# Ring loads of the adjacency for the middle pairs split into one DMA and one semaphore per unit

A Trainium2 kernel in raw Bass, reviewed for correctness before it was run.

## The reference

~~~python
import numpy as np
import jax
import jax.numpy as jnp
def _softmax(x, axis=-1):
    return jax.nn.softmax(x, axis=axis)
def _gelu(x):
    return jax.nn.gelu(x, approximate=True)
def _silu(x):
    return jax.nn.silu(x)
def _sigmoid(x):
    return jax.nn.sigmoid(x)
def _layernorm(x, axis=-1, eps=1e-05):
    m = jnp.mean(x, axis=axis, keepdims=True)
    v = jnp.var(x, axis=axis, keepdims=True)
    return (x - m) / jnp.sqrt(v + eps)
def _scatter_add(tgt, idx, src, axis=0):
    return tgt.at[idx].add(src)
def _segment_sum(src, seg, n):
    return jax.ops.segment_sum(src, seg, n)
kernel_name = 'mk_adj_preln_d1_adj_r2_0b76ef'
def setup_inputs(seed: int=0):
    np.random.seed(seed)
    _w = jnp.asarray
    def _rec_inputs():
        import jax
        import jax.numpy as jnp
        _gk = jax.random.key(seed)
        x = -0.0005207 + 1.001 * jax.random.normal(jax.random.fold_in(_gk, 1), (4096, 128), jnp.float32)
        _w = (1.0 + jnp.arange(4096, dtype=jnp.float32)) ** (-0.5)
        _w = _w / _w.mean()
        _pij = jnp.clip(0.00195312 * _w[:, None] * _w[None, :], 0.0, 1.0)
        _a = jax.random.uniform(jax.random.fold_in(_gk, 2), (4096, 4096)) < _pij
        adj = _a.astype(jnp.int32)
        return (x, adj)
    x, adj = _rec_inputs()
    def _L0_gnn_setup():
        import jax, jax.numpy as jnp
        import numpy as np
        N, IN_DIM, OUT_DIM = (4096, 128, 128)
        NEG_INF = -1000000000.0
        key = jax.random.key(seed)
        k1, k2, k3, k4 = jax.random.split(key, 4)
        X = jax.random.normal(k1, (N, IN_DIM), dtype=jnp.float32)
        A = jax.random.randint(k2, (N, N), 0, 2).astype(jnp.int32)
        W_fc = jax.random.normal(k3, (IN_DIM, OUT_DIM), dtype=jnp.float32) * (1.0 / np.sqrt(IN_DIM))
        b_fc = jnp.zeros((OUT_DIM,), dtype=jnp.float32)
        w_att = jax.random.normal(k4, (2 * OUT_DIM,), dtype=jnp.float32) * (1.0 / np.sqrt(2 * OUT_DIM))
        b_att = jnp.zeros((), dtype=jnp.float32)
        return {'X': X, 'A': A, 'W_fc': W_fc, 'b_fc': b_fc, 'w_att': w_att, 'b_att': b_att}
    _L0_gnn_all = _L0_gnn_setup()
    _L0_gnn_in = {k: v for k, v in _L0_gnn_all.items() if k in ('W_fc', 'b_fc', 'w_att', 'b_att')}
    del _L0_gnn_all
    return {'x': x, 'adj': adj, 'L0_gnn_W_fc': _L0_gnn_in['W_fc'], 'L0_gnn_b_fc': _L0_gnn_in['b_fc'], 'L0_gnn_w_att': _L0_gnn_in['w_att'], 'L0_gnn_b_att': _L0_gnn_in['b_att']}
def reference(x, adj, L0_gnn_W_fc, L0_gnn_b_fc, L0_gnn_w_att, L0_gnn_b_att):
    import jax
    import jax.numpy as jnp
    def _L0_gnn_ref(X, A, W_fc, b_fc, w_att, b_att):
        import jax, jax.numpy as jnp
        import numpy as np
        N, IN_DIM, OUT_DIM = (4096, 128, 128)
        NEG_INF = -1000000000.0
        H = X @ W_fc + b_fc
        d = H.shape[1]
        s_src = H @ w_att[:d]
        s_dst = H @ w_att[d:]
        scores = s_src[:, None] + s_dst[None, :] + b_att
        scores = jnp.where(A > 0, scores, jnp.float32(NEG_INF))
        alpha = jax.nn.softmax(scores, axis=1)
        return alpha @ H
    h = jnp.maximum(_layernorm(x, axis=-1), 0.0)
    x = x + _L0_gnn_ref(h, adj, L0_gnn_W_fc, L0_gnn_b_fc, L0_gnn_w_att, L0_gnn_b_att)
    return x
_drawn_inputs = setup_inputs
def setup_inputs(seed=0):
    import zlib
    import numpy as np
    out = dict(_drawn_inputs(seed))
    spreads = {'L0_gnn_b_fc': (0.0, 0.1)}
    factors = {}
    for name, (base, spread) in spreads.items():
        noise = np.random.default_rng([zlib.crc32(name.encode()), seed]).standard_normal(out[name].shape)
        drawn = base * np.exp(spread * noise) if base else spread * noise
        out[name] = jnp.asarray(drawn.astype(out[name].dtype))
    for name, factor in factors.items():
        out[name] = (out[name] * factor).astype(out[name].dtype)
    return out
~~~

## The kernel before

This version passed the check below.

Parts that the change does not touch are left out, as marked.

~~~python
from contextlib import ExitStack
import concourse.bass as bass
from concourse import mybir
P = 128
BLOCK = 512
ALU = mybir.AluOpType
ACT = mybir.ActivationFunctionType
BF16 = mybir.dt.bfloat16
F32 = mybir.dt.float32
F32R = mybir.dt.float32r
I32 = mybir.dt.int32
AX_X = mybir.AxisListType.X
RMAX = bass.bass_isa.ReduceOp.max
NEG_INF = -1.0e9
EPS = 1.0e-5
TINY = 1.0e-30
MAX_SPREAD = 60.0
LOWEST_SCORE = -9.0e8
HALF_NORM = 5.7
HIGH_BITS = -4096
STEEP = 1000.0
GROUPS = [(0, 4), (4, 3), (7, 1)]
RING = 4
MASKS = 6
STAGES = [(0, 4), (4, 8), (8, 16), (16, 32)]
SPANS = [(0, 8), (8, 16), (16, 32)]
def units_of(tiles):
    out = []
    for g, (_, width) in enumerate(GROUPS):
        step = 4 if width == 1 else 1
        out += [(g, t, step) for t in range(0, tiles, step)]
    return out
def gnn_kernel(nc, x, adj_0, adj_1, adj_2, adj, w_fc, w_fc_t_and_a, b_a_b_att, out):
    N, D = x.shape
    T = N // P
    BLOCKS = N // BLOCK
    PER = BLOCK // P
    CHUNKS = T // PER
    STAGE_OF = [next(k for k, (t0, t1) in enumerate(STAGES) if t0 <= t < t1) for t in range(T)]
    adj_g = [adj_0, adj_1, adj_2]
    UNITS = units_of(T)
    FIRST = [min(n for n, u in enumerate(UNITS) if u[0] == g) for g in range(len(GROUPS))]
    COUNT = [sum(u[0] == g for u in UNITS) for g in range(len(GROUPS))]
    LAST = len(UNITS) - 1
    LAST_PAIR = LAST // 2
    LAST_GROUP = len(GROUPS) - 1
    SPLITS = [(0, 1), (1, 2), (2, 4)] + [(t, t + PER) for t in range(PER, T, PER)]
    assert D == P and all(c % 4 == 0 for c in COUNT)
    def split_of(t):
        return next(i for i, (t0, t1) in enumerate(SPLITS) if t0 <= t < t1)
    SHARED = [n for n, u in enumerate(UNITS) if 20 <= n < LAST and n - FIRST[u[0]] >= 4]
    def shared_before(n):
        return sum(m < n for m in SHARED)
    def banks_before(g):
        return sum(w for _, w in GROUPS[:g])
    def fours_before(g):
        return FIRST[g] // 4
    with ExitStack() as ctx:
        def sb(name, shape, dt):
            return ctx.enter_context(nc.sbuf_tensor(name, shape, dt))
        def sem(name):
            return ctx.enter_context(nc.semaphore(name))
        ring = sb("ring", [P, RING, 8 * BLOCK], I32)
        mask = sb("mask", [P, MASKS, 4 * BLOCK], F32R)
        mask_16 = mask[:].rearrange("p m n -> p (m n)").bitcast(BF16).rearrange("p (m n two) -> p m n two", m=MASKS, two=2)
        x_sb = sb("x_sb", [P, T, D], F32)
        relu = sb("relu", [P, T, D], F32)
        high = sb("high", [P, T, D], F32R)
        low = sb("low", [P, T, D], F32R)
        weighted = sb("weighted", [P, 2, PER * D], F32)
        high_bits = sb("high_bits", [P, 2, PER * D], I32)
        row_sum = weighted[:, 0, :].rearrange("p (t d) -> p t d", t=PER)
        ones_over_n = weighted[:, 1, 0:P]
        sums_T = sb("sums_T", [P, 4, BLOCK], F32)
        den_rows = sb("den_rows", [P, BLOCK], F32)
        w_cols = sb("w_cols", [P, T, 32], BF16)
        pick = sb("pick", [P, 4], F32)
        half_steep = sb("half_steep", [P, 1], F32)
        ones_col = sb("ones_col", [P, 1], F32)
        w_sb = sb("w_sb", [P, D], F32)
        w_T_and_a = sb("w_T_and_a", [P, D + 2], F32)
        w_T = w_T_and_a[:, 0:D]
        a_cols = w_T_and_a[:, D:D + 2]
        a_wide = sb("a_wide", [P, 2, P], F32)
        v_rows = sb("v_rows", [P, 2, D], F32)
        product = sb("product", [P, D], F32)
        line = sb("line", [1, 3 * D + 1], F32)
        lines = sb("lines", [P, 3 * D + 1], F32)
        b_row = lines[:, 0:D]
        a_row = lines[:, D:3 * D].rearrange("p (c d) -> p c d", c=2)
        b_att_col = lines[:, 3 * D:3 * D + 1]
        ident = sb("ident", [P, P], F32)
        ones_row = sb("ones_row", [1, P], F32)
        mean_wide = sb("mean_wide", [P, P], F32)
        mean_H = sb("mean_H", [P, D], F32)
        stats = sb("stats", [P, T, 6], F32)
        neg_mean = sb("neg_mean", [P, T], F32)
        mean_diff = sb("mean_diff", [P, T], F32)
        var = sb("var", [P, T], F32)
        rstd = sb("rstd", [P, T], F32)
        minus_half_var = sb("minus_half_var", [P, T], F32)
        newton = sb("newton", [P, T], F32)
        seed = sb("seed", [P, T], I32)
        d_dot = sb("d_dot", [P, T], F32)
        d_raw = sb("d_raw", [P, T], F32)
        w_j = sb("w_j", [P, T], F32)
        w_rest = sb("w_rest", [P, T], F32)
        w_over_std = sb("w_over_std", [P, T], F32)
        dst_square = sb("dst_square", [P, 1], F32)
        minus_bound = sb("minus_bound", [P, 1], F32)
        den = sb("den", [P, 16], F32)
        is_empty = sb("is_empty", [P, len(GROUPS), 16], F32)
        inv_den = sb("inv_den", [P, 16], F32)
        neg_min = sb("neg_min", [P, 1], F32)
        neg_min_all = sb("neg_min_all", [P, 1], F32)
        ab_prod = a_wide[:]
        b_logits = sb("b_logits", [P, 2], F32)
        v_square = sb("v_square", [P, 1], F32)
        fits = sb("fits", [P, 2], F32)
        flag = sb("flag", [P, 1], I32)
        wide = ring[:].rearrange("p r n -> p (r n)")[:, 0:4 * N].rearrange("p (b j) -> p b j", j=N)
        gen_adj = wide[:, 0, :]
        gen_d = wide[:, 1, :].bitcast(F32)
        gen_score = wide[:, 2, :].bitcast(F32)
        gen_prob = wide[:, 3, :].bitcast(F32)
        d_logit = sb("d_logit", [P, T], F32)
        s_logit = sb("s_logit", [P, T], F32)
        gen_x = mean_wide
        gen_sums_T = sums_T[:, 0, 0:P]
        gen_neg_max = sb("gen_neg_max", [P, 1], F32)
        gen_sum = sb("gen_sum", [P, 1], F32)
        gen_inv_sum = sb("gen_inv_sum", [P, 1], F32)
        d_scratch = nc.dram_tensor("d_scratch", [P, T], F32)
        bank = ctx.enter_context(nc.psum_tensor("bank", [P, 8, BLOCK], F32))
        DEN_BANK, OUT_BANK, SMALL_BANK = 4, 5, 7
        ps_v = bank[:, 5, 0:2 * D]
        ps_lines = bank[:, 6, 0:3 * D + 1]
        ps_mean = bank[:, 7, P:2 * P]
        ps_mean_H = bank[:, 7, 2 * P:3 * P]
        ps_transposed = [bank[:, i, :] for i in range(2)]
        ps_gen_sums = bank[:, 2, 0:P]
        ps_gen = bank[:, 3, 0:D]
        w_T_and_a_landed = sem("w_T_and_a_landed")
        w_landed = sem("w_landed")
        line_landed = sem("line_landed")
        x_landed = [sem(f"x_landed{k}") for k in range(len(STAGES))]
        first_landed = [sem(f"first_landed{i}") for i in range(2)]
        pair_landed = [sem(f"pair_landed{c}") for c in range(RING)]
        next_to_last_landed = sem("next_to_last_landed")
        last_landed = [sem(f"last_landed{i}") for i in range(4)]
        cleared = sem("cleared")
        half_steep_ready = sem("half_steep_ready")
        ones_ready = sem("ones_ready")
        pick_set = sem("pick_set")
        constants_ready = sem("constants_ready")
        a_wide_ready = sem("a_wide_ready")
        v_in_psum = sem("v_in_psum")
        vector_chain = sem("vector_chain")
        pool_chain = sem("pool_chain")
        means_ready = sem("means_ready")
        late_means_ready = sem("late_means_ready")
        squares_ready = sem("squares_ready")
        relu_ready = sem("relu_ready")
        v_rows_ready = sem("v_rows_ready")
        lines_in_psum = sem("lines_in_psum")
        lines_ready = sem("lines_ready")
        d_ready = sem("d_ready")
        w_ready = sem("w_ready")
        w_over_std_ready = sem("w_over_std_ready")
        w_cols_ready = sem("w_cols_ready")
        weighted_ready = sem("weighted_ready")
        high_bits_ready = sem("high_bits_ready")
        high_ready = sem("high_ready")
        low_ready = sem("low_ready")
        masks_ready = sem("masks_ready")
        last_blocks_ready = sem("last_blocks_ready")
        last_masks_ready = sem("last_masks_ready")
        sums_done = sem("sums_done")
        sums_copied = sem("sums_copied")
        fours_done = sem("fours_done")
        den_rows_ready = sem("den_rows_ready")
        den_in_psum = sem("den_in_psum")
        den_read = sem("den_read")
        products_done = sem("products_done")
        results_ready = sem("results_ready")
        last_results_ready = sem("last_results_ready")
        row_sum_ready = sem("row_sum_ready")
        mean_in_psum = sem("mean_in_psum")
        mean_wide_ready = sem("mean_wide_ready")
        mean_H_in_psum = sem("mean_H_in_psum")
        neg_min_ready = sem("neg_min_ready")
        neg_min_all_ready = sem("neg_min_all_ready")
        path_chosen = sem("path_chosen")
        out_stored = sem("out_stored")
        gen_d_ready = sem("gen_d_ready")
        gen_d_stored = sem("gen_d_stored")
        gen_d_landed = sem("gen_d_landed")
        gen_rows_landed = sem("gen_rows_landed")
        gen_tile_free = sem("gen_tile_free")
        gen_setup = sem("gen_setup")
        gen_relu_ready = sem("gen_relu_ready")
        gen_chain = sem("gen_chain")
        gen_scores_ready = sem("gen_scores_ready")
        gen_probs_ready = sem("gen_probs_ready")
        gen_transposed = sem("gen_transposed")
        gen_probs_T_ready = sem("gen_probs_T_ready")
        gen_products = sem("gen_products")
        gen_sums_T_ready = sem("gen_sums_T_ready")
        gen_out_in_psum = sem("gen_out_in_psum")
        gen_result_ready = sem("gen_result_ready")
        gen_out_stored = sem("gen_out_stored")
        x_v = x.rearrange("(p t) d -> p t d", p=P)
        out_v = out.rearrange("(p t) d -> p t d", p=P)
        adj_v = adj.rearrange("(p t) j -> p t j", p=P)
        def unit_landed(engine, n):
            pair = n // 2
            if pair == 0:
                engine.wait_ge(first_landed[n], 16)
            elif n == LAST - 1:
                engine.wait_ge(next_to_last_landed, 16)
            else:
                engine.wait_ge(pair_landed[pair % RING], 16 * (pair // RING + (pair % RING > 0)))
        block = ctx.enter_context(nc.Block())
        @block.sync
        def _(sp):
            def slot_free(pair):
                after = 2 * (pair - RING) + 2
                sp.wait_ge(masks_ready, after)
                if shared_before(after) > 0:
                    sp.wait_ge(last_blocks_ready, shared_before(after))
            def load_x(k):
                tiles = slice(*STAGES[k])
                sp.dma_start(x_sb[:, tiles, :], x_v[:, tiles, :]).then_inc(x_landed[k], 16)
            load_x(0)
            load_x(1)
            for i in range(2):
                half = slice(i * 4 * BLOCK, (i + 1) * 4 * BLOCK)
                sp.dma_start(ring[:, 0, half], adj_g[0][0][:, half]).then_inc(first_landed[i], 16)
            load_x(2)
            for pair in range(1, LAST_PAIR):
                g, t0, step = UNITS[2 * pair]
                cols = 2 * step * GROUPS[g][1] * BLOCK
                if pair >= RING:
                    slot_free(pair)
                sp.dma_start(ring[:, pair % RING, 0:cols], adj_g[g][t0 // (2 * step)]).then_inc(pair_landed[pair % RING], 16)
                if pair == 2:
                    load_x(3)
            slot_free(LAST_PAIR)
            sp.dma_start(ring[:, LAST_PAIR % RING, 0:4 * BLOCK], adj_g[2][3][:, 0:4 * BLOCK]).then_inc(next_to_last_landed, 16)
            for i in range(PER):
                cols = slice((PER + i) * BLOCK, (PER + i + 1) * BLOCK)
                sp.dma_start(ring[:, LAST_PAIR % RING, cols], adj_g[2][3][:, cols]).then_inc(last_landed[i], 16)
            for k in range(BLOCKS - 1):
                sp.wait_ge(results_ready, k + 1)
                rows = slice(k * PER, (k + 1) * PER)
                sp.dma_start(out_v[:, rows, :], x_sb[:, rows, :]).then_inc(out_stored, 16)
            for m in range(1, PER, 2):
                row = (BLOCKS - 1) * PER + m
                sp.wait_ge(last_results_ready, m + 1)
                sp.dma_start(out_v[:, row, :], x_sb[:, row, :]).then_inc(out_stored, 16)
            sp.wait_ge(path_chosen, 1)
            general = sp.value_load(flag[0:1, 0:1], min_val=0, max_val=1)
            with sp.If(general != 0):
                sp.wait_ge(gen_d_ready, 1)
                sp.dma_start(d_scratch.ap(), d_logit[:]).then_inc(gen_d_stored, 16)
                sp.wait_ge(gen_d_stored, 16)
                sp.dma_start(gen_d, d_scratch.ap().rearrange("p t -> (p t)").partition_broadcast(P)).then_inc(gen_d_landed, 16)
                sp.wait_ge(out_stored, 16 * (BLOCKS - 1 + PER))
                with sp.Fori(0, T) as s:
                    sp.wait_ge(gen_tile_free, s + 1)
                    sp.dma_start(gen_adj, adj_v[:, bass.ds(s, 1), :].rearrange("p o j -> p (o j)")).then_inc(gen_rows_landed, 16)
                    sp.dma_start(gen_x[:], x_v[:, bass.ds(s, 1), :].rearrange("p o d -> p (o d)")).then_inc(gen_rows_landed, 16)
                    sp.wait_ge(gen_result_ready, s + 1)
                    sp.dma_start(out_v[:, bass.ds(s, 1), :].rearrange("p o d -> p (o d)"), gen_x[:]).then_inc(gen_out_stored, 16)
                    sp.wait_ge(gen_out_stored, s * 16 + 16)
                    sp.sem_inc(gen_tile_free, 1)
            sp.end_ifs()
        @block.gpsimd
        def _(pool):
            nc.gpsimd.memset(ones_row[:], 1.0).then_inc(ones_ready, 1)
            nc.gpsimd.memset(half_steep[:], -0.5 * STEEP).then_inc(half_steep_ready, 1)
            nc.gpsimd.memset(ident[:], 0.0).then_inc(cleared, 1)
            nc.gpsimd.memset(pick[:], 0.0).then_inc(cleared, 1)
            nc.gpsimd.memset(ones_col[:], 1.0).then_inc(cleared, 1)
            nc.gpsimd.memset(w_cols[:].rearrange("p t c -> p (t c)").bitcast(F32), 0.0).then_inc(cleared, 1)
            pool.wait_ge(w_T_and_a_landed, 16)
            nc.gpsimd.tensor_copy(a_wide[:], a_cols.unsqueeze(2).to_broadcast([P, 2, P])).then_inc(a_wide_ready, 1)
            pool.wait_ge(a_wide_ready, 1)
            pool.wait_ge(cleared, 4)
            for q in range(4):
                nc.gpsimd.memset(pick[32 * q:32 * q + 32, q:q + 1], 1.0).then_inc(pick_set, 1)
            pool.wait_ge(pick_set, 4)
            nc.gpsimd.affine_select(out=ident[:], in_=ident[:], compare_op=ALU.not_equal, fill=1.0, base=0,
                                    pattern=[[-1, P]], channel_multiplier=1).then_inc(constants_ready, 1)
            for k, (t0, t1) in enumerate(STAGES):
                tiles = slice(t0, t1)
                pool.wait_ge(w_ready, k + 1)
                nc.gpsimd.tensor_copy(w_cols[:, tiles, 0], w_j[:, tiles]).then_inc(pool_chain, 1)
                pool.wait_ge(pool_chain, 3 * k + 1)
                nc.gpsimd.tensor_tensor(w_rest[:, tiles], w_j[:, tiles], w_cols[:, tiles, 0], ALU.subtract).then_inc(pool_chain, 1)
                pool.wait_ge(pool_chain, 3 * k + 2)
                nc.gpsimd.tensor_copy(w_cols[:, tiles, 1], w_rest[:, tiles]).then_inc(pool_chain, 1)
                pool.wait_ge(pool_chain, 3 * k + 3)
                nc.gpsimd.tensor_tensor(w_cols[:, tiles, 2], w_rest[:, tiles], w_cols[:, tiles, 1], ALU.subtract).then_inc(w_cols_ready, 1)
            pool.wait_ge(neg_min_ready, 1)
            nc.gpsimd.partition_all_reduce(neg_min_all[:], neg_min[:], P, RMAX).then_inc(neg_min_all_ready, 1)
        @block.scalar
        def _(act):
            act.dma_start(w_T_and_a[:], w_fc_t_and_a).then_inc(w_T_and_a_landed, 16)
            act.dma_start(line[:], b_a_b_att.unsqueeze(0)).then_inc(line_landed, 16)
            act.dma_start(w_sb[:], w_fc).then_inc(w_landed, 16)
            def weigh(u):
                t0, t1 = SPLITS[u]
                if u >= 2:
                    act.wait_ge(low_ready, u - 1)
                for t in range(t0, t1):
                    at = slice((t - t0) * D, (t - t0 + 1) * D)
                    last = nc.scalar.activation(weighted[:, u % 2, at], relu[:, t, :], ACT.Copy, scale=w_over_std[:, t:t + 1])
                last.then_inc(weighted_ready, 1)
            def take_high(u):
                t0, t1 = SPLITS[u]
                act.wait_ge(high_bits_ready, u + 1)
                nc.scalar.copy(high[:, t0:t1, :].rearrange("p t d -> p (t d)"),
                               high_bits[:, u % 2, 0:(t1 - t0) * D].bitcast(F32)).then_inc(high_ready, 1)
            def relu_tiles(t0, t1):
                for t in range(t0, t1):
                    nc.scalar.activation(relu[:, t, :], x_sb[:, t, :], ACT.Relu, bias=neg_mean[:, t:t + 1]).then_inc(relu_ready, 1)
            LATE = SPANS[1][0]
            def late_means(t0, t1):
                if t0 in (SPANS[1][0], SPANS[2][0]):
                    act.wait_ge(x_landed[STAGE_OF[t0]], 16)
                for t in range(t0, t1):
                    nc.scalar.activation(low[:, t, :], x_sb[:, t, :], ACT.Copy, scale=-1.0 / D,
                                         accum_out=neg_mean[:, t:t + 1]).then_inc(late_means_ready, 1)
            def late_squares(t0, t1):
                for t in range(t0, t1):
                    act.wait_ge(late_means_ready, t - LATE + 1)
                    nc.scalar.activation(high[:, t, :], x_sb[:, t, :], ACT.Square, bias=neg_mean[:, t:t + 1],
                                         accum_out=var[:, t:t + 1]).then_inc(squares_ready, 1)
            def row_weights_of(k):
                tiles = slice(*STAGES[k])
                act.wait_ge(d_ready, k + 1)
                nc.scalar.activation(w_j[:, tiles], d_raw[:, tiles], ACT.Exp, bias=minus_bound[:]).then_inc(w_ready, 1)
            act.wait_ge(means_ready, 1)
            relu_tiles(0, 4)
            act.wait_ge(v_in_psum, 1)
            nc.scalar.copy(v_rows[:].rearrange("p c d -> p (c d)"), ps_v).then_inc(v_rows_ready, 1)
            relu_tiles(4, 8)
            row_weights_of(0)
            act.wait_ge(w_over_std_ready, 1)
            weigh(0)
            weigh(1)
            take_high(0)
            weigh(2)
            take_high(1)
            late_means(8, 12)
            take_high(2)
            late_means(12, 16)
            row_weights_of(1)
            late_squares(8, 12)
            act.wait_ge(w_over_std_ready, 2)
            weigh(3)
            late_squares(12, 16)
            take_high(3)
            relu_tiles(8, 16)
            act.wait_ge(lines_in_psum, 1)
            nc.scalar.copy(lines[:], ps_lines).then_inc(lines_ready, 1)
            late_means(16, 24)
            row_weights_of(2)
            late_means(24, 27)
            act.wait_ge(w_over_std_ready, 3)
            weigh(4)
            weigh(5)
            take_high(4)
            take_high(5)
            late_means(27, 32)
            late_squares(16, 32)
            relu_tiles(16, 32)
            row_weights_of(3)
            act.wait_ge(w_over_std_ready, 4)
            for u in range(6, 10):
                weigh(u)
                if u > 6:
                    take_high(u - 1)
            take_high(9)
            def copy_den(g):
                act.wait_ge(fours_done, (FIRST[g] + COUNT[g]) // 4)
                if g > 0:
                    act.wait_ge(den_in_psum, g)
                nc.scalar.copy(den_rows[:], bank[:, DEN_BANK, :]).then_inc(den_rows_ready, 1)
            def last_block(n):
                g, _, step = UNITS[n]
                cols = step * GROUPS[g][1] * BLOCK
                end = (n % 2 + 1) * cols
                unit_landed(act, n)
                act.wait_ge(fours_done, (n - MASKS) // 4 + 1)
                nc.scalar.activation(mask[:, n % MASKS, cols - BLOCK:cols], ring[:, n // 2 % RING, end - BLOCK:end], ACT.Sigmoid,
                                     bias=half_steep[:], scale=STEEP).then_inc(last_blocks_ready, 1)
            act.wait_ge(half_steep_ready, 1)
# ... lines 400 to 433 left out
        def _(dve):
# ... lines 435 to 439 left out
            def mask_unit(n):
                g, _, step = UNITS[n]
                cols = step * GROUPS[g][1] * BLOCK
                begin = n % 2 * cols
                if n in SHARED:
                    cols -= BLOCK
                unit_landed(dve, n)
                if n >= MASKS:
                    dve.wait_ge(fours_done, (n - MASKS) // 4 + 1)
                nc.vector.tensor_scalar(mask[:, n % MASKS, 0:cols], ring[:, n // 2 % RING, begin:begin + cols], 0.0, None,
                                        ALU.is_gt).then_inc(masks_ready, 1)
            def mask_quarter(n, i):
                if i == 0:
                    unit_landed(dve, n)
                    if n >= MASKS:
                        dve.wait_ge(fours_done, (n - MASKS) // 4 + 1)
                cols = slice(i * BLOCK, (i + 1) * BLOCK)
                last = nc.vector.tensor_scalar(mask[:, n % MASKS, cols], ring[:, n // 2 % RING, (n % 2 * 4 + i) * BLOCK:(n % 2 * 4 + i + 1) * BLOCK],
                                               0.0, None, ALU.is_gt)
                if i == 3:
# ... lines 460 to 470 left out
            def sum_of_halves():
                tiles = slice(*SPANS[0])
                return nc.vector.tensor_tensor(neg_mean[:, tiles], stats[:, tiles, 4], stats[:, tiles, 1], ALU.add)
            def negative_mean():
                tiles = slice(*SPANS[0])
                return nc.vector.tensor_scalar(neg_mean[:, tiles], neg_mean[:, tiles], -0.5, None, ALU.mult)
            def deviations(k, between):
                tiles = slice(*SPANS[k])
                def step(ins, i):
                    chain[0] += 1
                    ins.then_inc(vector_chain, 1)
                    between(i)
                    dve.wait_ge(vector_chain, chain[0])
                if k == 0:
# ... lines 485 to 488 left out
                    link(nc.vector.tensor_scalar(var[:, tiles], var[:, tiles], 1.0 / D, EPS, ALU.mult, ALU.add))
                    step(nc.vector.tensor_tensor(var[:, tiles], var[:, tiles], mean_diff[:, tiles], ALU.add), 0)
                else:
                    dve.wait_ge(squares_ready, tiles.stop - SPANS[1][0])
                    step(nc.vector.tensor_scalar(var[:, tiles], var[:, tiles], 1.0 / D, EPS, ALU.mult, ALU.add), 0)
                nc.vector.tensor_scalar(minus_half_var[:, tiles], var[:, tiles], -0.5, None, ALU.mult)
                step(nc.vector.tensor_scalar(seed[:, tiles], var[:, tiles].bitcast(I32), 1, None, ALU.logical_shift_right), 1)
                step(nc.vector.tensor_scalar(rstd[:, tiles].bitcast(I32), seed[:, tiles], -1.0, float(0x5F3759DF), ALU.mult, ALU.add), 2)
                for i in range(3, 12, 3):
                    step(nc.vector.tensor_tensor(newton[:, tiles], rstd[:, tiles], rstd[:, tiles], ALU.mult), i)
                    step(nc.vector.tensor_tensor(newton[:, tiles], newton[:, tiles], minus_half_var[:, tiles], ALU.mult), i + 1)
                    step(nc.vector.scalar_tensor_tensor(out=rstd[:, tiles], in0=newton[:, tiles], scalar=1.5, in1=rstd[:, tiles],
                                                        op0=ALU.add, op1=ALU.mult), i + 2)
            def between_0(i):
                if i == 5:
                    dve.wait_ge(v_rows_ready, 1)
                    nc.vector.scalar_tensor_tensor(out=product[:], in0=v_rows[:, 1, :], scalar=0.0, in1=v_rows[:, 1, :],
                                                   op0=ALU.max, op1=ALU.mult, accum_out=dst_square[:])
                elif 6 <= i < 10:
                    dot_of(i - 6)
                elif i == 10:
                    mask_quarter(0, 0)
            def between_1(i):
                if i < 8:
                    dot_of(8 + i)
            def between_2(i):
                if i < 4:
                    dot_of(16 + i)
                elif i < 8:
                    mask_quarter(12, i - 4)
                else:
                    dot_of(12 + i)
            def scores(k, last_dot=None):
                tiles = slice(*STAGES[k])
                if last_dot is not None:
                    link(last_dot)
                nc.vector.tensor_tensor(d_raw[:, tiles], d_dot[:, tiles], rstd[:, tiles], ALU.mult).then_inc(d_ready, 1)
            def row_weights(k):
                tiles = slice(*STAGES[k])
                dve.wait_ge(w_ready, k + 1)
                nc.vector.tensor_tensor(w_over_std[:, tiles], w_j[:, tiles], rstd[:, tiles], ALU.mult).then_inc(w_over_std_ready, 1)
            def split(u):
                t0, t1 = SPLITS[u]
                cols = (t1 - t0) * D
                dve.wait_ge(weighted_ready, u + 1)
                if u >= 2:
                    dve.wait_ge(high_ready, u - 1)
                nc.vector.tensor_scalar(high_bits[:, u % 2, 0:cols], weighted[:, u % 2, 0:cols].bitcast(I32), HIGH_BITS, None,
                                        ALU.bitwise_and).then_inc(high_bits_ready, 1)
                dve.wait_ge(high_bits_ready, u + 1)
                nc.vector.tensor_tensor(low[:, t0:t1, :].rearrange("p t d -> p (t d)"), weighted[:, u % 2, 0:cols],
                                        high_bits[:, u % 2, 0:cols].bitcast(F32), ALU.subtract).then_inc(low_ready, 1)
            def inverse_of(g):
                count = GROUPS[g][1] * PER
# ... lines 543 to 550 left out
            def result_of(g, b, done):
# ... lines 552 to 560 left out
                for m in range(PER):
                    row = x_sb[:, k * PER + m, :]
                    col = slice(m * width + b, m * width + b + 1)
                    last = nc.vector.scalar_tensor_tensor(out=row, in0=bank[:, OUT_BANK + k % 2, m * D:(m + 1) * D],
                                                          scalar=inv_den[:, col], in1=row, op0=ALU.mult, op1=ALU.add)
# ... lines 566 to 620 left out
            for n in range(20, LAST):
# ... lines 622 to 638 left out
                if n in range(23, 23 + CHUNKS):
                    for i in range(PER):
                        t = (n - 23) * PER + i
                        if n == 23:
                            last = nc.vector.tensor_scalar(row_sum[:, i, :], relu[:, t, :], rstd[:, t:t + 1], None, ALU.mult)
                        else:
                            last = nc.vector.scalar_tensor_tensor(out=row_sum[:, i, :], in0=relu[:, t, :], scalar=rstd[:, t:t + 1],
                                                                  in1=row_sum[:, i, :], op0=ALU.mult, op1=ALU.add)
# ... lines 647 to 679 left out
            for i in range(PER):
                cols = slice(i * BLOCK, (i + 1) * BLOCK)
                dve.wait_ge(last_landed[i], 16)
                far = slice((PER + i) * BLOCK, (PER + i + 1) * BLOCK)
                nc.vector.tensor_scalar(mask[:, LAST % MASKS, cols], ring[:, LAST_PAIR % RING, far], 0.0, None,
                                        ALU.is_gt).then_inc(last_masks_ready, 1)
            result_of(1, 2, results_ready)
# ... lines 687 to 729 left out
        def _(pe):
# ... lines 731 to 737 left out
            def sums(n, tiles=None):
                g, t0, step = UNITS[n]
                width = GROUPS[g][1]
                if n < LAST:
                    pe.wait_ge(masks_ready, n + 1)
                if n in SHARED:
                    pe.wait_ge(last_blocks_ready, shared_before(n + 1))
                for i in tiles or range(step):
                    t = t0 + i
                    if n == LAST:
                        pe.wait_ge(last_masks_ready, i + 1)
                    if g == 0 and t in [s[0] for s in SPLITS]:
                        pe.wait_ge(high_ready, split_of(t) + 1)
                    for b in range(width):
                        if g > 0 and t == 0:
                            pe.wait_ge(sums_copied, banks_before(g - 1) + b + 1)
                        cols = slice((i * width + b) * BLOCK, (i * width + b + 1) * BLOCK)
                        nc.tensor.matmul(bank[:, b, :], high[:, t, :], mask[:, n % MASKS, cols],
                                         start=(t == 0), stop=False)
                    if g == 0 and t in [s[0] for s in SPLITS]:
                        pe.wait_ge(low_ready, split_of(t) + 1)
                    for b in range(width):
                        cols = slice((i * width + b) * BLOCK, (i * width + b + 1) * BLOCK)
                        last = nc.tensor.matmul(bank[:, b, :], low[:, t, :], mask[:, n % MASKS, cols],
                                                start=False, stop=(t == T - 1))
                        if t == T - 1:
                            last.then_inc(sums_done, 1)
            def denominators(first):
                g = UNITS[first][0]
                width = GROUPS[g][1]
                if first == FIRST[g] and g > 0:
                    pe.wait_ge(den_rows_ready, g)
                if g == 0:
# ... lines 771 to 773 left out
                for n in range(first, first + 4):
                    _, t0, step = UNITS[n]
                    for q in range(width * step):
                        t = t0 + q // width
                        last = nc.tensor.matmul(bank[32 * q:32 * q + 32, DEN_BANK, :], w_cols[:, t, :],
                                                mask_16[:, n % MASKS, q * BLOCK:(q + 1) * BLOCK, 1],
# ... lines 780 to 782 left out
            def den_columns(g):
                width = GROUPS[g][1]
                rows = 32 * width if width > 1 else P
                of = pick[0:rows, 0:width] if width > 1 else ones_col[:]
                pe.wait_ge(den_rows_ready, g + 1)
                if g > 0:
# ... lines 789 to 802 left out
            for n in range(0, LAST, 2):
                g = UNITS[n][0]
                sums(n)
                if n + 1 < LAST:
                    sums(n + 1)
                else:
                    sums(LAST, range(PER - 1))
                    pe.wait_ge(last_masks_ready, PER)
# ... lines 811 to 838 left out
            with pe.If(general != 0):
                with pe.Fori(0, T) as s:
# ... lines 841 to 843 left out
                    for k in range(CHUNKS + 1):
# ... lines 845 to 851 left out
                        if k >= 1:
                            j = k - 1
                            pe.wait_ge(gen_probs_T_ready, s * CHUNKS + j + 1)
                            for q in range(PER):
                                last = nc.tensor.matmul(ps_gen_sums, relu[:, j * PER + q, :], weighted[:, j % 2, q * P:(q + 1) * P],
                                                        start=(j == 0 and q == 0), stop=(j == CHUNKS - 1 and q == PER - 1))
                            last.then_inc(gen_products, 1)
                    pe.wait_ge(gen_sums_T_ready, s + 1)
                    nc.tensor.matmul(ps_gen, gen_sums_T, w_sb[:], start=True, stop=True).then_inc(gen_out_in_psum, 1)
            pe.end_ifs()
def kernel(x, adj, L0_gnn_W_fc, L0_gnn_b_fc, L0_gnn_w_att, L0_gnn_b_att):
# ... lines 863 to 872 left out
    for g, (b0, width) in enumerate(GROUPS):
        step = 4 if width == 1 else 1
        step *= 2
        part = adj_t[:, :, b0 * BLOCK:(b0 + width) * BLOCK].reshape(tiles // step, step, P, width * BLOCK)
        parts[f"adj_{g}"] = np.ascontiguousarray(part.transpose(0, 2, 1, 3)).reshape(tiles // step, P, step * width * BLOCK)
    arrays = {
        "x": x, **parts, "adj": adj, "w_fc": w,
# ... lines 880 to 883 left out
    ins = [nc.dram_tensor(k, v.shape, mybir.dt.from_np(v.dtype), kind="ExternalInput").ap() for k, v in arrays.items()]
    out = nc.dram_tensor("out", x.shape, mybir.dt.from_np(x.dtype), kind="ExternalOutput").ap()
# ... lines 886 to 888 left out
~~~

## The change

Between the first and the last pair, the adjacency reaches the ring in pairs of units, and a unit's mask could start only after the whole pair had landed. For pairs 10 to 17 the load is now two half-pair DMAs, each with its own semaphore per ring slot, so the first unit of a pair can be masked while the second is still arriving. `unit_landed` picks the semaphore and count for each pair. The counts for pairs that still load whole skip the halved pairs.

~~~diff
--- before.py
+++ after.py
@@ -21,8 +21,9 @@
 STEEP = 1000.0
 GROUPS = [(0, 4), (4, 3), (7, 1)]
 RING = 4
 MASKS = 6
+HALVED = range(10, 18)
 STAGES = [(0, 4), (4, 8), (8, 16), (16, 32)]
 SPANS = [(0, 8), (8, 16), (16, 32)]
 def units_of(tiles):
     out = []
@@ -145,8 +146,9 @@
         line_landed = sem("line_landed")
         x_landed = [sem(f"x_landed{k}") for k in range(len(STAGES))]
         first_landed = [sem(f"first_landed{i}") for i in range(2)]
         pair_landed = [sem(f"pair_landed{c}") for c in range(RING)]
+        half_landed = [[sem(f"half_landed{c}_{i}") for i in range(2)] for c in range(RING)]
         next_to_last_landed = sem("next_to_last_landed")
         last_landed = [sem(f"last_landed{i}") for i in range(4)]
         cleared = sem("cleared")
         half_steep_ready = sem("half_steep_ready")
@@ -215,12 +217,15 @@
         def unit_landed(engine, n):
             pair = n // 2
             if pair == 0:
                 engine.wait_ge(first_landed[n], 16)
+            elif pair in HALVED:
+                engine.wait_ge(half_landed[pair % RING][n % 2], 16 * ((pair - HALVED.start) // RING + 1))
             elif n == LAST - 1:
                 engine.wait_ge(next_to_last_landed, 16)
             else:
-                engine.wait_ge(pair_landed[pair % RING], 16 * (pair // RING + (pair % RING > 0)))
+                whole = [p for p in range(1, pair + 1) if p % RING == pair % RING and p not in HALVED]
+                engine.wait_ge(pair_landed[pair % RING], 16 * len(whole))
         block = ctx.enter_context(nc.Block())
         @block.sync
         def _(sp):
             def slot_free(pair):
@@ -241,9 +246,14 @@
                 g, t0, step = UNITS[2 * pair]
                 cols = 2 * step * GROUPS[g][1] * BLOCK
                 if pair >= RING:
                     slot_free(pair)
-                sp.dma_start(ring[:, pair % RING, 0:cols], adj_g[g][t0 // (2 * step)]).then_inc(pair_landed[pair % RING], 16)
+                if pair in HALVED:
+                    for i in range(2):
+                        half = slice(i * cols // 2, (i + 1) * cols // 2)
+                        sp.dma_start(ring[:, pair % RING, half], adj_g[g][t0 // (2 * step)][:, half]).then_inc(half_landed[pair % RING][i], 16)
+                else:
+                    sp.dma_start(ring[:, pair % RING, 0:cols], adj_g[g][t0 // (2 * step)]).then_inc(pair_landed[pair % RING], 16)
                 if pair == 2:
                     load_x(3)
             slot_free(LAST_PAIR)
             sp.dma_start(ring[:, LAST_PAIR % RING, 0:4 * BLOCK], adj_g[2][3][:, 0:4 * BLOCK]).then_inc(next_to_last_landed, 16)
~~~

## The check

The check is the build for the chip, then a run in the instruction-level simulator with its race detector on. The run must end, and the outputs must be finite and agree with the reference within bounds. The ways it can end:

A. it passes
B. a data race: two accesses to the same memory (SBUF, PSUM or DRAM) that nothing orders, a PSUM bank conflict among them
C. a semaphore race: a wait that different increments can meet, or an increment or clear that is not ordered with a wait and can change what the wait sees
D. deadlock or hang: instructions wait on each other for ever, whether the build finds the cycle, the simulator stops, or the run times out
E. NaN or inf turns up in an output or on the way
F. wrong values: finite, but they differ from the reference by more than the check allows
G. a read of memory that was never written or still holds another tile's data, or an access out of bounds
H. the build refuses the kernel: no space, an operand or instruction that the hardware rules do not allow, or a check of the builder such as low-precision accumulation
I. the chip stops the program with an error

## The review, before the run

**Shape of the schedule.** T is 32, so the three groups give 32, 32 and 8 units. `LAST` is 71 and `LAST_PAIR` is 35. `HALVED = range(10, 18)` covers units 20 to 35: the last twelve of group 0 and the first four of group 1.

**Counts on `half_landed`.** Pairs 10, 11, 12, 13 use slots 2, 3, 0, 1, and pairs 14 to 17 use the same slots again. Each of the eight semaphores gets two increments of 16. The wait `16 * ((pair - HALVED.start) // RING + 1)` gives 16 for pairs 10–13 and 32 for pairs 14–17. These agree.

**Counts on `pair_landed`.** The old closed form would be too high after the halved pairs, so it had to change.
- The new list starts at 1, because pair 0 uses `first_landed`.
- Slot 2: pairs 2, 6, 18 wait for 16, 32, 48, and the DMAs on that semaphore up to pair 18 are exactly those.
- Slot 3: pairs 3, 7, 19 wait for 16, 32, 48.
- Slot 0: pairs 4, 8, 20 wait for 16, 32, 48.
- Slot 1: pairs 1, 5, 9, 21 wait for 16, 32, 48, 64.
- Unit 70 still takes `next_to_last_landed`, and unit 71 uses `last_landed` directly. Neither pair is halved, so the branch order is harmless.

**Which half each reader touches.** In group 0 the DMA `cols` is 4096, so the halves are 0:2048 and 2048:4096. `mask_unit` computes `begin = n % 2 * cols` with unit `cols` 2048, before the shared block is subtracted. `last_block` reads `end - BLOCK:end` with `end = (n % 2 + 1) * cols`, which lies inside the same half. In group 1 the split is at 1536 in both DMA and reader. No visible reader of unit n needs the other half. The source slice `adj_g[g][t0 // (2 * step)][:, half]` has the destination's shape and dtype.

**Ring reuse.** `slot_free(pair)` waits for `masks_ready` at `2 * (pair - RING) + 2` and for the shared ScalarE blocks before it.
- Pair 14 over pair 10: the waits are 22 masks and `shared_before(22)` = 2. VectorE and ScalarE have therefore finished units 20 and 21, each after waiting on its own half, so both old DMAs are ordered before both new ones.
- Pair 16 over pair 12 is awkward, since 1536:3072 crosses the old 2048 boundary. The wait for 26 masks and 6 shared blocks covers both old halves.
- Pair 18, whole, over pair 14: 30 masks and 10 shared blocks cover units 28 and 29, which waited for 32 on both halves.
- Pairs 20 and 21 over 16 and 17: units 32 to 35 are not in `SHARED`, so VectorE is the only reader. The waits for 34 and 36 masks cover them.

**Semaphore races.** The DMA page of the Trainium skill warns that two transfers in flight on one semaphore can satisfy a wait early, because engines finish separately. Here the second increment of each half semaphore is issued only after `slot_free`, hence after both VectorE and ScalarE passed the wait for 16. The two halves of one pair use different semaphores. The `pair_landed` increments for pairs 18 to 21 follow the earlier waits through the same chain.

**Deadlock.** SP issues the halves back to back after the same `slot_free`. No new wait precedes any DMA, and every consumer wait has its increment.

**Build.** Eight more semaphores bring the visible total to about 87, under the 256 on the core, of which some are reserved. No SBUF or PSUM is added. The names are unique, and `half` and `i` shadow nothing still in use.

**Numerics and uninitialised reads.** The same bytes land at the same addresses and the masks are computed as before.

**Least trust.** The omitted parts of the ScalarE and VectorE programs deserve the least trust. A direct wait on `pair_landed` there, or a read of the odd unit resting on the even unit's wait, would break. Every ring reader shown for units 20 to 35 goes through `unit_landed` with its own n, so this is unlikely.

Chances: A 93%, B 2%, C 1.5%, D 1.5%, E 0.3%, F 0.7%, G 0.4%, H 0.5%, I 0.1%.

Forecast: A

## The result

The version passed the check. It also gave the right result on a Trainium2 chip.

## An earlier try

An earlier version of this change failed with a semaphore race:

~~~text
SemaphoreRace: Activation (I-468) waits for semaphore $113 half_landed0 >= 16, which can be met by SP (I-74) (incremented it to 16) and also by SP (I-83) (incremented it to 64): on hardware the wait may pass after either.
~~~

From that version to this one:

~~~diff
--- before.py
+++ after.py
@@ -141,19 +141,19 @@
         ps_transposed = [bank[:, i, :] for i in range(2)]
         ps_gen_sums = bank[:, 2, 0:P]
         ps_gen = bank[:, 3, 0:D]
         w_T_and_a_landed = sem("w_T_and_a_landed")
         w_landed = sem("w_landed")
         line_landed = sem("line_landed")
         x_landed = [sem(f"x_landed{k}") for k in range(len(STAGES))]
         first_landed = [sem(f"first_landed{i}") for i in range(2)]
         pair_landed = [sem(f"pair_landed{c}") for c in range(RING)]
-        half_landed = [sem(f"half_landed{i}") for i in range(2)]
+        half_landed = [[sem(f"half_landed{c}_{i}") for i in range(2)] for c in range(RING)]
         next_to_last_landed = sem("next_to_last_landed")
         last_landed = [sem(f"last_landed{i}") for i in range(4)]
         cleared = sem("cleared")
         half_steep_ready = sem("half_steep_ready")
         ones_ready = sem("ones_ready")
         pick_set = sem("pick_set")
         constants_ready = sem("constants_ready")
         a_wide_ready = sem("a_wide_ready")
         v_in_psum = sem("v_in_psum")
@@ -213,19 +213,19 @@
         gen_out_stored = sem("gen_out_stored")
         x_v = x.rearrange("(p t) d -> p t d", p=P)
         out_v = out.rearrange("(p t) d -> p t d", p=P)
         adj_v = adj.rearrange("(p t) j -> p t j", p=P)
         def unit_landed(engine, n):
             pair = n // 2
             if pair == 0:
                 engine.wait_ge(first_landed[n], 16)
             elif pair in HALVED:
-                engine.wait_ge(half_landed[n % 2], 16 * (pair - HALVED.start + 1))
+                engine.wait_ge(half_landed[pair % RING][n % 2], 16 * ((pair - HALVED.start) // RING + 1))
             elif n == LAST - 1:
                 engine.wait_ge(next_to_last_landed, 16)
             else:
                 whole = [p for p in range(1, pair + 1) if p % RING == pair % RING and p not in HALVED]
                 engine.wait_ge(pair_landed[pair % RING], 16 * len(whole))
         block = ctx.enter_context(nc.Block())
         @block.sync
         def _(sp):
             def slot_free(pair):
@@ -244,19 +244,19 @@
             load_x(2)
             for pair in range(1, LAST_PAIR):
                 g, t0, step = UNITS[2 * pair]
                 cols = 2 * step * GROUPS[g][1] * BLOCK
                 if pair >= RING:
                     slot_free(pair)
                 if pair in HALVED:
                     for i in range(2):
                         half = slice(i * cols // 2, (i + 1) * cols // 2)
-                        sp.dma_start(ring[:, pair % RING, half], adj_g[g][t0 // (2 * step)][:, half]).then_inc(half_landed[i], 16)
+                        sp.dma_start(ring[:, pair % RING, half], adj_g[g][t0 // (2 * step)][:, half]).then_inc(half_landed[pair % RING][i], 16)
                 else:
                     sp.dma_start(ring[:, pair % RING, 0:cols], adj_g[g][t0 // (2 * step)]).then_inc(pair_landed[pair % RING], 16)
                 if pair == 2:
                     load_x(3)
             slot_free(LAST_PAIR)
             sp.dma_start(ring[:, LAST_PAIR % RING, 0:4 * BLOCK], adj_g[2][3][:, 0:4 * BLOCK]).then_inc(next_to_last_landed, 16)
             for i in range(PER):
                 cols = slice((PER + i) * BLOCK, (PER + i + 1) * BLOCK)
                 sp.dma_start(ring[:, LAST_PAIR % RING, cols], adj_g[2][3][:, cols]).then_inc(last_landed[i], 16)
~~~

## Which parts matter

Each of these was run through the same check:

- the change without its part at lines 222 to 222 (from `engine.wait_ge(pair_landed[pair % RING], 16 * (pair // RING + (pair % `) of the kernel before: deadlocked ("DeadlockException: Deadlock detected! / simulate(): machine quiescent with 5 timeline(s) still parked — deadlock: /   core 0 I-1089: parked on SemWait { wait: SyncWait { sync_type: semaphore, id: 111, ant_name: Some("pair_landed2"), wait_mode: sem_ge_imm, wait_value: Some(80), wait_reg: None }, receive_overhead_ns: 11 }")
- the change without its part at lines 245 to 245 (from `sp.dma_start(ring[:, pair % RING, 0:cols], adj_g[g][t0 // (2 * step)])`) of the kernel before: deadlocked ("DeadlockException: Deadlock detected! / simulate(): machine quiescent with 6 timeline(s) still parked — deadlock: /   core 0 I-1743: parked on SemWait { wait: SyncWait { sync_type: semaphore, id: 150, ant_name: Some("masks_ready"), wait_mode: sem_ge_imm, wait_value: Some(21), wait_reg: None }, receive_overhead_ns: 12 }")

## Why

The riskiest place is the semaphore that tells VectorE and ScalarE that a half pair is in the ring. An earlier try shows how it can fail. There, one semaphore per half parity served all four slots: `half_landed[i]`, waited on with `16 * (pair - HALVED.start + 1)`.

Pairs 10 to 13 use four different slots. `slot_free(13)` asks only for `masks_ready` at 20, and no unit below 20 is in `SHARED`. SP can therefore issue the loads of pairs 10, 11, 12 and 13 before anyone has passed the wait for unit 20. That makes four increments of 16 on one semaphore, with a wait for 16 still open. The detector said this: the wait for `half_landed0 >= 16` can be met by the increment to 16 and also by the one to 64.

The final version indexes the semaphore by slot: `half_landed[pair % RING][n % 2]`. Each of the eight semaphores then receives two increments, the second from the pair four later. That load is issued only after `slot_free`. For pair 14 this is 22 masks and `shared_before(22)` = 2 ScalarE blocks, so both engines have passed the waits for 16 on units 20 and 21. No two loads that count on one of these eight semaphores can be in flight together. The wait values, 16 for pairs 10 to 13 and 32 for pairs 14 to 17, match the increments.

Two runs with a part left out show that both other edits are needed.

**The whole-pair count.** The old formula `16 * (pair // RING + (pair % RING > 0))` gives 80 for pair 18. `pair_landed[2]` is incremented by pairs 2, 6 and 18, then by 22 and 26.
- In code order, SP issues pair 18 first, which takes the semaphore to 48. It then reaches `slot_free(22)`, which wants 38 masks and so units 36 and 37.
- The reader of unit 36 wants 80, which only pair 26's load can supply. SP stops ahead of pair 22 until unit 36 is masked, and unit 36 waits for SP.
- The run parked on `pair_landed2` at 80, as counted. The list `whole` gives 48 instead.

**The split load.** Without it, SP loads the middle pairs whole and increments `pair_landed`, while `unit_landed` waits on `half_landed` for unit 20. Nothing ever increments that semaphore.
- The printed wait is a later victim: `masks_ready` at 21. In the code shown, TensorE asks for that value in `sums(20)` through `pe.wait_ge(masks_ready, n + 1)`; `slot_free` asks only for even values.
- The wait on `half_landed` follows from the code. The quoted part of the message does not print it.

The bytes also hold. In group 0 both the DMA and `mask_unit` split at 2048, and in group 1 both split at 1536. `last_block` reads the end of its own half. Pair 16 writes across pair 12's old boundary, but `slot_free(16)` waits for 26 masks and 6 shared blocks, which covers both old halves.

Dropping `// RING` from the wait would ask 32 for pair 11 on a semaphore whose second increment sits behind `slot_free(15)`. That wants units 22 and 23 masked, so it would be a cycle (not run). Putting both halves of a slot on one semaphore was also not run.

The evidence does not settle whether the split makes the kernel faster, since no timing is shown. Nor does it show the omitted ScalarE and VectorE lines, except through the pass itself.

## On a chip

This version also gave the right result on a Trainium2 chip, so what stays open is mainly whether other timings could differ, and its speed, which nothing shown reports. By the Trainium skill's DMA page, a load raises its semaphore in pieces from up to 16 engines, so a count shared by loads in flight can be met early. The printed `slot_free` waits keep two loads of one half semaphore from being in flight together.

## The review in hindsight

The forecast of a pass was right. The deciding step was "the second increment of each half semaphore is issued only after `slot_free`, hence after both VectorE and ScalarE passed the wait for 16". That is the property the earlier try lacked and that the detector tests.

The count of 48 for pair 18 on slot 2 and the remark that the old closed form would be too high both match the left-out run that parked at 80.

One thing was not worked out: how many half loads can be in flight at once. `slot_free(13)` needs only 20 masks, so four pairs, which is eight half loads and four of each parity, can be outstanding while unit 20 still waits. That number explains why the index `[pair % RING]` is needed and why two semaphores would fail. The review closed the race without it, so this is a gap in explanation and changes nothing in the result. Its least-trusted place, the omitted engine code, caused no failure.

## What to carry to other kernels

When loads into a ring move to new semaphores, count how many loads can be issued before each wait passes. If two that raise the same semaphore can be outstanding together, an early wait can be met by the wrong one; giving each half of each slot its own semaphore, with reuse gated on every engine that waits on it, removed the race here. Then recompute the counts on the old semaphores, because a formula that assumed every load still used them waited for increments that could never come. Change producer and waiter together, and remember that the parked wait a deadlock message prints may be a victim further down the chain.
